# A change to a kernel

A Trainium2 kernel in raw Bass. Each change is traced through the code before it is run; then its result is given, and at the end why.

## The inputs

From the reference program:

~~~python
kernel_name = 'mk_recurrent_d2_jaxref_r8_2d42fd'
~~~

The reference program's inputs, by name, type and shape:

~~~text
L0_attn_in_features: float32 [8, 256, 128]
L0_attn_w_q: float32 [1024, 128]
L0_attn_w_k: float32 [1024, 128]
L0_attn_w_v: float32 [1024, 128]
L0_attn_w_o: float32 [128, 1024]
L0_ffn_wi: float32 [512, 128]
L0_ffn_bi: float32 [512]
L0_ffn_wo: float32 [128, 512]
L0_ffn_bo: float32 [128]
L0_ffn_lora_A: float32 [8, 16, 128]
L0_ffn_lora_B: float32 [8, 512, 16]
L0_ffn_gate_w: float32 [8, 128]
L0_ffn_gate_b: float32 [8]
L1_attn_Wq: float32 [256, 128]
L1_attn_Wk: float32 [256, 128]
L1_attn_Wv: float32 [256, 128]
L1_attn_Wo: float32 [128, 256]
L1_attn_lq1: float32 [16, 8]
L1_attn_lk1: float32 [16, 8]
L1_attn_lq2: float32 [16, 8]
L1_attn_lk2: float32 [16, 8]
L1_attn_rms_scale: float32 [16]
L1_ffn_Wr: float32 [128, 32]
L1_ffn_br: float32 [32]
L1_ffn_Wg_s: float32 [128, 64]
L1_ffn_bg_s: float32 [64]
L1_ffn_Wu_s: float32 [128, 64]
L1_ffn_bu_s: float32 [64]
L1_ffn_Wd_s: float32 [64, 128]
L1_ffn_bd_s: float32 [128]
L1_ffn_Wg: float32 [32, 128, 64]
L1_ffn_bg: float32 [32, 64]
L1_ffn_Wu: float32 [32, 128, 64]
L1_ffn_bu: float32 [32, 64]
L1_ffn_Wd: float32 [32, 64, 128]
L1_ffn_bd: float32 [32, 128]
~~~

## The kernel

This version passes the check below. Parts that the changes do not touch are left out, as marked.

~~~python
from contextlib import ExitStack
import numpy as np
import concourse.bass as bass
from concourse import mybir
ALU = mybir.AluOpType
ACT = mybir.ActivationFunctionType
F32 = mybir.dt.float32
BF16 = mybir.dt.bfloat16
U32 = mybir.dt.uint32
AX = mybir.AxisListType.X
P = 128
D = 128
BATCHES, SEQ = 8, 256
CHUNK = 512
CB = CHUNK // SEQ
TILES = CHUNK // P
CHUNKS = BATCHES * SEQ // CHUNK
EPS = 1e-5
MASKED = -1e30
TWO_ONES = float(np.array([0x3F803F80], np.uint32).view(np.float32)[0])
OT = 1024 // P
E0, R0 = 8, 16
FB = 512 // P
SCALE0 = 1.0 / 32.0
HEADS, DH = 16, 8
HC = 2 * HEADS
DV = 2 * DH
HR = 3
VW1 = 32
SCALE1 = 1.0 / float(np.sqrt(DH))
TERM_PAIRS = 6
TERMS = TERM_PAIRS * DH
TERMS_OF = ((slice(2, 5), slice(0, 6, 5), slice(1, 2)), (slice(0, 3), slice(3, 6, 2), slice(4, 5)))
MROWS = TERMS + 2
KROWS = MROWS + 3
HALF = 64
LAM0 = 0.8
GROUPS = 4
GH = HEADS // GROUPS
GHC = 2 * GH
E1, INNER = 32, 64
PAIRS = E1 // 2
TOPK = 8
QUAD = 32
BLOCKS = SEQ // QUAD
UNITS = 3 * GROUPS
STEPS = PAIRS + 1
FRONT = ("load", "norm0", "scale0", "turn0", "keys0", "router0", "inner0", "scores0", "picks0", "probs0", "hidden0",
         "hidden1", "out0", "back0", "norm1", "scale1", "turn1", "router1", "choose1", "queries1", "keys1", "store", "values1",
         "weights1")
RING = ("turn0", "keys0", "inner0", "scores0", "picks0", "probs0", "hidden0", "hidden1", "out0", "turn1", "router1",
        "queries1", "keys1", "values1", "max", "score", "fin")
BANK4 = ("minus", "values", "weights1", "out1")
def order(text):
    return [tuple(int(x) if x.isdigit() else x for x in token.split("/")) for token in text.split()]
PROGRAM = order("""
    load/0 load/1 norm0/0 scale0/0 turn0/0 norm0/1 keys0/0 router0/0 inner0/0 picks0/0 scale0/1 scores0/0 hidden0/0
# ... lines 58 to 114 left out
TAKERS = [step for step in PROGRAM if step[0] in RING]
USERS4 = [step for step in PROGRAM if step[0] in BANK4]
RANK = {step: n for n, step in enumerate(TAKERS)}
RANK4 = {step: n for n, step in enumerate(USERS4)}
N_WEIGHTS = 11 + 4 + 1 + 4 + P // DV
N_CONSTS = 4
N_MASKS = 10
ROOM_ROWS_IN = 16 * 4
QK_IN = 16 * 2 * 2
MROWS_IN = 16 * 2
N_SETUP_VEC = 6
def build(nc, t):
    with ExitStack() as ctx:
        def sb(name, shape, dt=F32):
            return ctx.enter_context(nc.sbuf_tensor(name, shape, dt))
        def sem(name):
            return ctx.enter_context(nc.semaphore(name))
        pairs = [ctx.enter_context(nc.psum_tensor(f"scores{n}", [P, 2, 512], F32)) for n in range(2)]
        single = [ctx.enter_context(nc.psum_tensor(f"bank{n}", [P, 512], F32)) for n in range(4, 8)]
        bank = [pairs[0][:, 0, :], pairs[0][:, 1, :], pairs[1][:, 0, :], pairs[1][:, 1, :]] + [s[:, :] for s in single]
        ident = sb("ident", [P, P])
        ident_h = sb("ident_h", [P, 3, P], BF16)
        mask_h = sb("mask_h", [P, 3, P], BF16)
        identb, mask_q = ident_h[:, 1, :], mask_h[:, 1, :]
        minus_half = sb("minus_half", [P, HC])
        late_key = sb("late_key", [2, SEQ], BF16)
        early_query = sb("early_query", [2, SEQ], BF16)
        iota8 = sb("iota8", [P, E0])
        mt = sb("mt", [P, P])
        vo = sb("vo", [P, P])
        wi_t = sb("wi_t", [P, 512])
        bi = sb("bi", [P, FB])
        wo_t = sb("wo_t", [P, FB, P])
        bo = sb("bo", [P, 1])
        bo2 = sb("bo2", [P, 1])
        la = sb("la", [P, E0 * R0])
        lb = sb("lb", [P, 512])
        gate_w = sb("gate_w", [P, E0])
        gate_b = sb("gate_b", [P, E0])
        wq1 = sb("wq1", [P, 2 * P])
        wk1 = sb("wk1", [P, 2 * P])
        wv1 = sb("wv1", [P, 2 * P])
        wo1 = sb("wo1", [P, 2, P])
        wo1s = sb("wo1s", [P, 2, P])
        rms_col = sb("rms_col", [P, 1])
        lam_in = sb("lam_in", [P, 4, HEADS * DH])
        lam_e = sb("lam_e", [P, 2, HEADS])
        lam = sb("lam", [P, HEADS])
        lamq = sb("lamq", [P, GROUPS])
        wr = sb("wr", [P, E1])
        br = sb("br", [P, E1])
        wg = sb("wg", [P, E1 * INNER])
        wu = sb("wu", [P, E1 * INNER])
        wd = sb("wd", [P, PAIRS, P])
        bg = sb("bg", [P, PAIRS + 1])
        bgh = sb("bgh", [P, PAIRS + 1])
        bu = sb("bu", [P, PAIRS + 1])
# ... lines 172 to 184 left out
        rl0_of = [sb(f"rl0_{n}", [P, TILES]) for n in range(2)]
        logit_of = [sb(f"logit_{n}", [P, TILES, E0]) for n in range(2)]
        lexp_of = [sb(f"lexp_{n}", [P, TILES, E0 + 2]) for n in range(2)]
        lsum_of = [sb(f"lsum_{n}", [P, TILES]) for n in range(2)]
        top_of = [sb(f"top_{n}", [P, TILES, 8]) for n in range(2)]
        topi_of = [sb(f"topi_{n}", [P, TILES, 8], U32) for n in range(2)]
        topf_of = [sb(f"topf_{n}", [P, TILES, 2]) for n in range(2)]
        pick_of = [sb(f"pick_{n}", [P, 2, TILES, E0]) for n in range(2)]
        hvs_of = [sb(f"hvs_{n}", [P, TILES]) for n in range(2)]
        x1 = sb("x1", [P, 2, TILES, D])
# ... lines 195 to 241 left out
        def tiles(name):
            return [r[name].rearrange("p (c d) -> p c d", c=TILES) for r in room_of]
        def halves(name):
            return [r[name].rearrange("p (j t) -> p j t", j=2) for r in room_of]
        x_of, xn_of, vw_of, tmp0_of, gate0_of = tiles("x"), tiles("xn"), tiles("vw"), tiles("tmp0"), tiles("yk")
        xnt_of, yk_of = ([r[name] for r in room_of] for name in ("xnt", "yk"))
        pt0_of, umt_of, hb_of = halves("pt0"), halves("umt"), halves("hb")
        ha_of = [r["ha"].rearrange("p (f t) -> p f t", f=FB) for r in room_of]
        p0_of = [room[:, 0:2 * CHUNK].rearrange("p (n q) -> p n q", q=SEQ)
                 for room in (gt[:, :, :].rearrange("p n t -> p (n t)"), room_of[1]["ha"], room_of[0]["ha"], room_of[0]["ha"])]
        um_of = [r["hb"].rearrange("p (j c e) -> p j c e", j=2, c=TILES) for r in room_of]
        xn1 = tmp0_of[0]
        kq_room = ha_of[0][:, :, :].rearrange("p f t -> p (f t)").rearrange("p (a c) -> p a c", a=2)
# ... lines 255 to 264 left out
        s_ffn_in = sem("ffn_in")
        s_rooms = sem("rooms")
        s_room_rows = sem("room_rows")
        s_mt_done = sem("mt_done")
        s_vo_done = sem("vo_done")
        s_mt_copied = sem("mt_copied")
        s_vo_copied = sem("vo_copied")
        s_setup_vec = sem("setup_vec")
        s_bo_done = sem("bo_done")
        s_setup_act = sem("setup_act")
        s_lam_exp = sem("lam_exp")
        s_x_in0 = sem("x_in0")
        s_x_in1 = sem("x_in1")
        s_var0 = sem("var0")
        s_rstd0 = sem("rstd0")
        s_power = sem("power")
        s_xn0 = sem("xn0")
        s_xnt_ps = sem("xnt_ps")
        s_xnt_sb = sem("xnt_sb")
        s_yk_ps = sem("yk_ps")
        s_yk_sb = sem("yk_sb")
        s_vw_ps = sem("vw_ps")
        s_vw_sb = sem("vw_sb")
        s_s0_ps = sem("s0_ps")
        s_nb0 = sem("nb0")
        s_p0_done = sem("p0_done")
        s_pt_ps = sem("pt_ps")
        s_pt_sb = sem("pt_sb")
        s_att_ps = sem("att_ps")
        s_logits_ps = sem("logits_ps")
        s_u_ps = sem("u_ps")
        s_lsub = sem("lsub")
        s_lexp_done = sem("lexp_done")
        s_um_done = sem("um_done")
        s_umt_ps = sem("umt_ps")
        s_umt_sb = sem("umt_sb")
        s_inter_ps = [sem("inter_ps_even"), sem("inter_ps_odd")]
        s_inter2_ps = [sem("inter2_ps_even"), sem("inter2_ps_odd")]
        s_ha_done = [sem("ha_done_even"), sem("ha_done_odd")]
        s_hb_done = [sem("hb_done_even"), sem("hb_done_odd")]
        s_hsum_done = [sem("hsum_done_even"), sem("hsum_done_odd")]
        s_zt_ps = sem("zt_ps")
        s_zt_sb = sem("zt_sb")
# ... lines 308 to 349 left out
        s_pk_done = sem("pk_done")
        s_pk_masked = sem("pk_masked")
        s_pv_ps = sem("pv_ps")
        s_oc_done = sem("oc_done")
        s_osq = sem("osq")
        s_ms_done = sem("ms_done")
        s_orms_done = sem("orms_done")
        s_oct_sb = sem("oct_sb")
        s_s1_ps = sem("s1_ps")
        s_s1_read = sem("s1_read")
        s_fth_done = sem("fth_done")
        s_fg_done = sem("fg_done")
        s_fin_ps = sem("fin_ps")
        s_z_read = sem("z_read")
        s_out_done = sem("out_done")
        s_out_stored = sem("out_stored")
        s_dve_link = sem("dve_link")
        s_qk_in = [[s_qk_in00, s_qk_in01], [s_qk_in10, s_qk_in11]]
        s_parts_stored = [s_parts_stored0, s_parts_stored1]
        s_wb_in = [s_wb_in0, s_wb_in1]
        s_x_in = [s_x_in0, s_x_in1]
        PER = dict(x_in=16, var0=1, rstd0=1, xn0=TILES, xnt_ps=1, xnt_sb=1, yk_ps=1, yk_sb=1, vw_ps=1, vw_sb=1,
                   s0_ps=CB, nb0=1, p0_done=TILES, pt_ps=CB, pt_sb=CB, att_ps=1, logits_ps=1, u_ps=1, lsub=1,
                   lexp_done=1, um_done=2, umt_ps=2, umt_sb=2, inter_ps=FB, inter2_ps=FB, ha_done=FB, hb_done=FB,
                   hsum_done=FB, zt_ps=1, zt_sb=1, z_ps=1, z_read=1, th0_done=TILES, var1=1, rstd1=1, xn1_done=TILES, xnt1_ps=1,
                   xnt1_sb=1, router_ps=1, rl_done=1, rexp_done=1, w_done=1, wt_ps=1, wt_sb=1, wt_stored=16,
                   qk_ps=4, qk_rest=4, part1=4, part2=4, part3=4, parts_stored=16 * 6, v_ps=2, v_sb=2,
                   max_ps=CB * UNITS, nmax_done=CB * UNITS, mp_done=CB, mrow_ps=CB, mrow_sb=CB, mrow_in=CB * MROWS_IN,
                   sc_ps=CB * UNITS, pk_done=CB * UNITS, pk_masked=CB * UNITS, pv_ps=CB * GROUPS,
                   oc_done=CB * GROUPS, osq=CB, ms_done=CB, orms_done=CB,
                   oct_sb=CB, s1_ps=1, s1_read=1, fth_done=1, fg_done=1, fin_ps=1, out_done=1, out_stored=16)
        def at(i, name, k):
            return i * PER[name] + k
        def gates(n):
            return n // STEPS * PAIRS + min(n % STEPS, PAIRS)
        def side(c):
            return int(c == 1)
        def pair_of(step):
            if step[0] == "back0":
                return RANK["out0", step[1]] % 2
            return RANK[step] % 2
        def group(c, b, g):
            return (c * CB + b) * GROUPS + g
        def unit(c, b, g, u):
            return 3 * group(c, b, g) + u
        def ring_free(pe, step):
            if RANK[step] < 2:
                return
            kind, c, *rest = TAKERS[RANK[step] - 2]
            if kind == "max":
                pe.wait_ge(s_nmax_done, unit(c, *rest) + 1)
            elif kind == "score":
                pe.wait_ge(s_pk_done, unit(c, *rest) + 1)
            elif kind == "turn0":
                pe.wait_ge(s_xnt_sb, at(c, "xnt_sb", 1))
            elif kind == "keys0":
                pe.wait_ge(s_yk_sb, at(c, "yk_sb", 1))
                pe.wait_ge(s_lsub, at(c, "lsub", 1))
            elif kind == "inner0":
                pe.wait_ge(s_vw_sb, at(c, "vw_sb", 1))
                pe.wait_ge(s_um_done, at(c, "um_done", 2))
            elif kind == "scores0":
                pe.wait_ge(s_p0_done, at(c, "p0_done", TILES))
# ... lines 413 to 434 left out
        def bank4_free(pe, step):
            if RANK4[step] < 1:
                return
            kind, c, *rest = USERS4[RANK4[step] - 1]
            if kind == "minus":
                pe.wait_ge(s_mrow_sb, at(c, "mrow_sb", rest[0] + 1))
            elif kind == "values":
                pe.wait_ge(s_oc_done, group(c, *rest) + 1)
            elif kind == "weights1":
                pe.wait_ge(s_wt_sb, at(c, "wt_sb", 1))
            elif kind == "out1":
                pe.wait_ge(s_s1_read, at(c, "s1_read", 1))
# ... lines 447 to 449 left out
        def _(sp):
            def steps(program):
                for step in program:
# ... lines 453 to 457 left out
                    elif kind == "store":
                        for n in range(2):
                            for a in range(3):
                                done, name = ((s_part1, "part1"), (s_part2, "part2"), (s_part3, "part3"))[a]
                                terms = TERMS_OF[n][a]
                                for f in range(2):
                                    sp.wait_ge(done, at(c, name, 2 * n + f + 1))
                                    dst = t["parts_dram"][c, n, f * 2 * GH:(f + 1) * 2 * GH].rearrange("h m d w t -> (h m d) w t")
                                    src = parts[:, a, 2 * n + f, :].unsqueeze(1)
                                    sp.dma_start(dst[:, terms, :], src.to_broadcast([P, len(range(TERM_PAIRS)[terms]), CHUNK])).then_inc(
                                        s_parts_stored[f], 16)
                    elif kind == "fetch":
# ... lines 470 to 504 left out
            def load(dst, src):
                sp.dma_start(dst, src).then_inc(s_weights_in, 16)
                n_weights[0] += 1
# ... lines 508 to 510 left out
            sp.dma_start(gate_b[:, :], t["gate_b"].partition_broadcast(P)).then_inc(s_early_in, 16)
            sp.dma_start(la[:, :], t["la"]).then_inc(s_early_in, 16)
            sp.dma_start(vo_room, t["wvo"]).then_inc(s_vo_in, 16)
            steps(PROGRAM[1:2])
# ... lines 515 to 532 left out
            for dst, rows in ((qa, early_query), (ka, late_key)):
                for m in range(2):
                    row = m * HALF + TERMS
                    sp.dma_start(dst[row:row + 2, :, :, :].rearrange("r b h q -> r (b h) q"),
                                 rows[:, :].unsqueeze(1).to_broadcast([2, CB * HEADS, SEQ])).then_inc(s_room_rows, 16)
            steps(PROGRAM[2:])
            sp.wait_ge(s_out_stored, at(CHUNKS - 1, "out_stored", 16))
        wall = 16 * N_WEIGHTS
        @block.tensor
        def _(pe):
            mm = nc.tensor.matmul
            def fold(b, room, done):
                for o in range(OT):
                    last = mm(bank[b][:, 0:P], room[:, 0, o * P:(o + 1) * P], room[:, 1, o * P:(o + 1) * P],
                              start=(o == 0), stop=(o == OT - 1))
                last.then_inc(done, 1)
            pe.wait_ge(s_consts_ready, N_CONSTS)
            def front(name, c, pair):
                one, two = pairs[pair][:, 0, :], pairs[pair][:, 1, :]
                if name == "turn0":
                    pe.wait_ge(s_xn0, at(c, "xn0", TILES))
                    for k in range(TILES):
                        last = nc.tensor.transpose(one[:, k * P:(k + 1) * P], xn_of[side(c)][:, k, :], ident[:, :])
                    last.then_inc(s_xnt_ps, 1)
                elif name == "keys0":
                    if c == 0:
                        pe.wait_ge(s_early_in, 16 * 3)
                    pe.wait_ge(s_xnt_sb, at(c, "xnt_sb", 1))
                    for k in range(TILES):
                        last = mm(two[:, k * E0:(k + 1) * E0], xnt_of[side(c)][:, k * P:(k + 1) * P], gate_w[:, :], start=(k == 0), stop=True, skip_group_check=True)
                    last.then_inc(s_logits_ps, 1)
                    if c == 0:
                        pe.wait_ge(s_kq_in, 16)
                        fold(4, kq_room, s_mt_done)
                        pe.wait_ge(s_mt_copied, 1)
                    mm(one, mt[:, :], xnt_of[side(c)][:, :], start=True, stop=True).then_inc(s_yk_ps, 1)
                elif name == "inner0":
                    for k in range(TILES):
                        last = mm(one[:, k * P:(k + 1) * P], xnt_of[side(c)][:, k * P:(k + 1) * P], la[:, :], start=(k == 0), stop=True, skip_group_check=True)
                    last.then_inc(s_u_ps, 1)
                    if c == 0:
                        pe.wait_ge(s_vo_in, 16)
                        fold(5, vo_room, s_vo_done)
                        pe.wait_ge(s_vo_copied, 1)
                    for k in range(TILES):
                        last = mm(two[:, k * P:(k + 1) * P], xnt_of[side(c)][:, k * P:(k + 1) * P], vo[:, :], start=(k == 0), stop=True, skip_group_check=True)
                    last.then_inc(s_vw_ps, 1)
                elif name == "scores0":
                    if c == 0:
                        pe.wait_ge(s_masks_ready, N_MASKS)
                    pe.wait_ge(s_yk_sb, at(c, "yk_sb", 1))
                    for b in range(CB):
                        s = pairs[pair][:, b, :]
                        base = b * SEQ
                        mm(s[:, 0:P], identb, mask_q, start=True, stop=False, skip_group_check=True)
                        mm(s[:, 2 * P:3 * P], identb, mask_q, start=False, stop=False, skip_group_check=True)
                        mm(s[:, 0:P], xnt_of[side(c)][:, base:base + P], yk_of[side(c)][:, base:base + P], start=False, stop=True, skip_group_check=True)
                        mm(s[:, P:3 * P], xnt_of[side(c)][:, base + P:base + SEQ], yk_of[side(c)][:, base:base + SEQ], start=False, stop=True,
                           skip_group_check=True).then_inc(s_s0_ps, 1)
                elif name == "picks0":
                    for j in range(2):
                        pe.wait_ge(s_um_done, at(c, "um_done", j + 1))
                        for k in range(TILES):
                            last = nc.tensor.transpose(pairs[pair][:, j, k * P:(k + 1) * P], um_of[side(c)][:, j, k, :], ident[:, :])
                        last.then_inc(s_umt_ps, 1)
                elif name == "probs0":
                    for b in range(CB):
                        pe.wait_ge(s_p0_done, at(c, "p0_done", 2 * b + 2))
# ... lines 601 to 604 left out
                elif name.startswith("hidden"):
# ... lines 606 to 608 left out
                    for n, f in enumerate(blocks):
                        mm(pairs[pair][:, n, :], wi_t[:, f * P:(f + 1) * P], xnt_of[side(c)][:, :], start=True, stop=False, skip_group_check=True)
                        if f == 0:
                            pe.wait_ge(s_umt_sb, at(c, "umt_sb", 1))
                        mm(pairs[pair][:, n, :], lb[:, f * P:(f + 1) * P], umt_of[side(c)][:, 0, :], start=False, stop=True,
                           skip_group_check=True).then_inc(s_inter_ps[c % 2], 1)
                    for n, f in enumerate(blocks):
                        if f == 0:
                            pe.wait_ge(s_umt_sb, at(c, "umt_sb", 2))
                        pe.wait_ge(s_ha_done[c % 2], at(c // 2, "ha_done", f + 1))
                        mm(pairs[pair][:, n, :], lb[:, f * P:(f + 1) * P], umt_of[side(c)][:, 1, :], start=False, stop=True,
                           skip_group_check=True).then_inc(s_inter2_ps[c % 2], 1)
                elif name == "out0":
                    pe.wait_ge(s_vw_sb, at(c, "vw_sb", 1))
                    for b in range(CB):
                        pe.wait_ge(s_pt_sb, at(c, "pt_sb", b + 1))
                        k = 2 * b
                        mm(one[:, k * P:(k + 1) * P], pt0_of[side(c)][:, b, 0:P], vw_of[side(c)][:, k, :], start=(b == 0), stop=True, skip_group_check=True)
                        mm(one[:, (k + 1) * P:(k + 2) * P], pt0_of[side(c)][:, b, P:2 * P], vw_of[side(c)][:, k, :], start=False, stop=False, skip_group_check=True)
                        last = mm(one[:, (k + 1) * P:(k + 2) * P], pt0_of[side(c)][:, b, 2 * P:3 * P], vw_of[side(c)][:, k + 1, :], start=False, stop=True, skip_group_check=True)
                    last.then_inc(s_att_ps, 1)
                    pe.wait_ge(s_hsum_done[c % 2], at(c // 2, "hsum_done", FB))
                    for f in range(FB):
                        last = mm(two, wo_t[:, f, :], ha_of[side(c)][:, f, :], start=(f == 0), stop=(f == FB - 1), skip_group_check=True)
                    last.then_inc(s_zt_ps, 1)
                elif name == "back0":
                    pe.wait_ge(s_zt_sb, at(c, "zt_sb", 1))
                    for k in range(TILES):
                        last = nc.tensor.transpose(two[:, k * P:(k + 1) * P], hb_of[side(c)][:, 0, k * P:(k + 1) * P], ident[:, :])
                    last.then_inc(s_z_ps, 1)
                elif name == "turn1":
                    pe.wait_ge(s_xn1_done, at(c, "xn1_done", TILES))
                    for k in range(TILES):
                        last = nc.tensor.transpose(one[:, k * P:(k + 1) * P], xn1[:, k, :], ident[:, :])
                    last.then_inc(s_xnt1_ps, 1)
                elif name == "router1":
# ... lines 645 to 647 left out
                    for k in range(TILES):
                        last = mm(one[:, k * E1:(k + 1) * E1], xnt1[:, c % 2, k * P:(k + 1) * P], wr[:, :], start=(k == 0), stop=True, skip_group_check=True)
                    last.then_inc(s_router_ps, 1)
                elif name in ("queries1", "keys1"):
# ... lines 652 to 655 left out
                elif name == "values1":
                    pe.wait_ge(s_xnt1_sb, at(c, "xnt1_sb", 1))
                    for k in range(TILES):
                        last = mm(pairs[pair][:, k // 2, (k % 2) * 2 * P:(k % 2 + 1) * 2 * P], xnt1[:, c % 2, k * P:(k + 1) * P], wv1[:, :],
                                  start=(k % 2 == 0), stop=True, skip_group_check=True)
                        if k % 2:
                            last.then_inc(s_v_ps, 1)
# ... lines 663 to 680 left out
            def up(n):
                c, j = divmod(n, STEPS)
                if j == PAIRS:
                    return
                if n:
                    pe.wait_ge(s_h_done, n)
                mm(bank[6], wu[:, j * P:(j + 1) * P], xnt1[:, c % 2, :], start=True, stop=True).then_inc(s_up_ps, 1)
            def down(n):
                c, j = divmod(n, STEPS)
                pe.wait_ge(s_h_done, n + 1)
                if j == 0:
                    if c:
                        pe.wait_ge(s_fg_done, at(c - 1, "fg_done", 1))
                if j == PAIRS:
                    pe.wait_ge(s_wt_sb, at(c, "wt_sb", 1))
                    m = mm(bank[7], wds[:, :], hs[:, c % 2, :], start=False, stop=True)
                else:
                    m = mm(bank[7], wd[:, j, :], h1[:, n % HR, :], start=(j == 0), stop=False)
                m.then_inc(s_acc_ps, 1)
            def scores(pair, b, row, cols, stat, move, rows, h0, tile0, width, masked):
                per = 512 // cols
                s = [pairs[pair][:, m, :].rearrange("p (h c) -> p h c", c=cols) for m in range(2)]
                if masked:
                    for part in range(2):
                        keys = slice(part * HALF, (part + 1) * HALF)
                        for m in range(2):
                            half = slice(m * HALF, (m + 1) * HALF)
                            mm(s[m][:, :, keys], ident_h[half, 1 - m + part, :],
                               mask_h[half, 1 - m + part, keys].unsqueeze(1).to_broadcast([HALF, per, HALF]),
                               start=(part == 0), stop=False, skip_group_check=True)
                for h in range(per):
                    for m in range(2):
                        half = slice(m * HALF, m * HALF + rows)
                        last = mm(s[m][:, h, :], stat[half, b, h0 + h, row:row + P], move[half, b, h0 + h, tile0:tile0 + width],
                                  start=(h == 0 and not masked), stop=True, skip_group_check=True)
                return last
            for step in PROGRAM:
                kind, c, *rest = step
# ... lines 719 to 741 left out
                elif kind == "minus":
                    b = rest[0]
                    pe.wait_ge(s_mp_done, at(c, "mp_done", b + 1))
                    for q in range(2):
                        last = mm(bank[4][0:3 * HC, q * P:(q + 1) * P],
                                  mparts[:, 2 * b + q, :, :, :].rearrange("p m a h -> p (m a h)"), identb,
                                  start=(q == 0), stop=True, skip_group_check=True)
                    last.then_inc(s_mrow_ps, 1)
                elif kind == "score":
# ... lines 751 to 758 left out
                elif kind == "values":
# ... lines 760 to 765 left out
                    for hh in range(GH):
                        head = g * GH + hh
                        mm(o[32 * hh:32 * hh + 32, :, :], v1[:, 2 * b, head, :], pk0[g % 2][:, 2 * hh:2 * hh + 2, :],
                           start=True, stop=False, skip_group_check=True)
                    pe.wait_ge(s_pk_masked, 3 * n + 3)
                    for hh in range(GH):
                        head = g * GH + hh
                        last = mm(o[32 * hh:32 * hh + 32, :, P:SEQ], v1[:, 2 * b + 1, head, :], pk1[g % 2][:, 2 * hh:2 * hh + 2, :],
                                  start=False, stop=True, skip_group_check=True)
                    last.then_inc(s_pv_ps, 1)
                elif kind == "out1":
# ... lines 777 to 786 left out
        def _(act):
            A = nc.scalar.activation
            def front(name, c, pair):
                if name == "scale0":
                    act.wait_ge(s_rstd0, at(c, "rstd0", 1))
                    for k in range(TILES):
                        A(xn_of[side(c)][:, k, :], x_of[side(c)][:, k, :], ACT.Identity, bias=shift_of[side(c)][:, k:k + 1],
# ... lines 794 to 796 left out
                        act.wait_ge(s_xnt1_ps, c)
                    act.wait_ge(s_rstd1, at(c, "rstd1", 1))
                    for k in range(TILES):
                        A(xn1[:, k, :], x1[:, c % 2, k, :], ACT.Identity, bias=shift_of[side(c)][:, k:k + 1],
                          scale=rstd_of[side(c)][:, k:k + 1]).then_inc(s_xn1_done, 1)
                elif name == "turn0":
                    act.wait_ge(s_xnt_ps, at(c, "xnt_ps", 1))
                    A(xnt_of[side(c)][:, :], pairs[pair][:, 0, :], ACT.Copy).then_inc(s_xnt_sb, 1)
                elif name == "keys0":
                    if c == 0:
                        act.wait_ge(s_mt_done, 1)
                        A(mt[:, :], bank[4][:, 0:P], ACT.Copy).then_inc(s_mt_copied, 1)
                    act.wait_ge(s_yk_ps, at(c, "yk_ps", 1))
                    A(yk_of[side(c)][:, :], pairs[pair][:, 0, :], ACT.Copy).then_inc(s_yk_sb, 1)
                elif name == "router0":
                    act.wait_ge(s_lsub, at(c, "lsub", 1))
                    A(lexp_of[side(c)][:, :, :], lexp_of[side(c)][:, :, :], ACT.Exp).then_inc(s_lexp_done, 1)
                elif name == "inner0":
                    if c == 0:
                        act.wait_ge(s_vo_done, 1)
                        A(vo[:, :], bank[5][:, 0:P], ACT.Copy).then_inc(s_vo_copied, 1)
                    act.wait_ge(s_vw_ps, at(c, "vw_ps", 1))
                    A(vw_of[side(c)][:, :, :], pairs[pair][:, 1, :].rearrange("p (c d) -> p c d", d=D), ACT.Copy).then_inc(s_vw_sb, 1)
                elif name == "scores0":
                    act.wait_ge(s_nb0, at(c, "nb0", 1))
                    for k in range(TILES):
                        w = P if k % 2 == 0 else SEQ
                        o = 0 if k % 2 == 0 else P
                        A(p0_of[c][:, k, 0:w], pairs[pair][:, k // 2, o:o + w], ACT.Exp, bias=nbias0_of[side(c)][:, k:k + 1], scale=SCALE0,
                          accum_out=l0_of[side(c)][:, k:k + 1]).then_inc(s_p0_done, 1)
                elif name == "picks0":
                    for j in range(2):
                        act.wait_ge(s_umt_ps, at(c, "umt_ps", j + 1))
                        A(umt_of[side(c)][:, j, :], pairs[pair][:, j, :], ACT.Copy).then_inc(s_umt_sb, 1)
                elif name == "probs0":
                    for b in range(CB):
                        act.wait_ge(s_pt_ps, at(c, "pt_ps", b + 1))
                        A(pt0_of[side(c)][:, b, :], pairs[pair][:, b, 0:3 * P], ACT.Copy).then_inc(s_pt_sb, 1)
                elif name.startswith("hidden"):
                    if c == 0 and name == "hidden0":
                        act.wait_ge(s_ffn_in, 16 * 5)
                    for n in range(2):
                        f = 2 * int(name[6:]) + n
                        act.wait_ge(s_inter_ps[c % 2], at(c // 2, "inter_ps", f + 1))
# ... lines 841 to 856 left out
                elif name == "turn1":
                    act.wait_ge(s_xnt1_ps, at(c, "xnt1_ps", 1))
                    if c >= 2:
# ... lines 860 to 862 left out
                        act.wait_ge(s_v_ps, at(c - 2, "v_ps", 2))
                    A(xnt1[:, c % 2, :], pairs[pair][:, 0, :], ACT.Copy).then_inc(s_xnt1_sb, 1)
                elif name == "router1":
                    act.wait_ge(s_rl_done, at(c, "rl_done", 1))
                    A(rexp[:, :, :], rlog[:, :, :], ACT.Exp, scale=-1.0).then_inc(s_rexp_done, 1)
                elif name in ("queries1", "keys1"):
# ... lines 869 to 872 left out
                    for f in range(2):
                        act.wait_ge(s_qk_ps, at(c, "qk_ps", first + f + 1))
                        A(parts[:, 0, first + f, :], pairs[pair][:, f, :], ACT.Copy).then_inc(s_part1, 1)
                    for f in range(2):
                        act.wait_ge(s_qk_rest, at(c, "qk_rest", first + f + 1))
                        A(parts[:, 1, first + f, :], qkf[:, first + f, :], ACT.Copy).then_inc(s_part2, 1)
                elif name == "values1":
                    if c:
# ... lines 881 to 883 left out
                    for n in range(2):
                        act.wait_ge(s_v_ps, at(c, "v_ps", n + 1))
                        A(v1[:, 2 * n:2 * n + 2, :, 0:DV].rearrange("p c h d -> p (c h) d"),
                          pairs[pair][:, n, :].rearrange("p (g d) -> p g d", d=DV), ACT.Copy).then_inc(s_v_sb, 1)
                elif name == "weights1":
                    if c >= 2:
                        act.wait_ge(s_acc_ps, (c - 1) * STEPS)
                        act.wait_ge(s_wt_stored, at(c - 2, "wt_stored", 16))
                    act.wait_ge(s_wt_ps, at(c, "wt_ps", 1))
                    A(hs[INNER:INNER + E1, c % 2, :], bank[4][0:E1, :], ACT.Copy).then_inc(s_wt_sb, 1)
            for step in PROGRAM:
                kind, c, *rest = step
# ... lines 896 to 911 left out
                elif kind == "minus":
                    b = rest[0]
                    act.wait_ge(s_mrow_ps, at(c, "mrow_ps", b + 1))
                    A(mrows[:, b * SEQ:(b + 1) * SEQ], bank[4][0:3 * HC, 0:SEQ], ACT.Copy).then_inc(s_mrow_sb, 1)
                elif kind == "score":
                    b, g, u = rest
# ... lines 918 to 936 left out
        def _(pool):
            def const(ins):
                ins.then_inc(s_consts_ready, 1)
            def mask(ins):
                ins.then_inc(s_masks_ready, 1)
            const(pool.iota(iota8[:, :], pattern=[[1, E0]], base=0, channel_multiplier=0, allow_small_or_imprecise_dtypes=True))
            const(pool.memset(minus_half[:, :], -0.5))
            const(pool.memset(ident[:, :], 0.0))
# ... lines 945 to 969 left out
            for step in PROGRAM:
                kind, c, *rest = step
                if kind == "norm0":
                    pool.wait_ge(s_var0, at(c, "var0", 1))
                    pw(rstd_of[side(c)][:, :], vare_of[side(c)][:, :], minus_half[:, 0:TILES], ALU.pow).then_inc(s_power, 1)
                    pool.wait_ge(s_power, powers[0])
# ... lines 976 to 1017 left out
        def _(dve):
            V = nc.vector
            count = [0]
            def link(ins):
                count[0] += 1
                ins.then_inc(s_dve_link, 1)
                dve.wait_ge(s_dve_link, count[0])
            def setup(ins):
                ins.then_inc(s_setup_vec, 1)
# ... lines 1027 to 1046 left out
            def statistics(c, src, var_ready):
                for k in range(TILES):
                    ins = V.bn_stats(stats_of[side(c)][:, k, :], src[:, k, :])
                link(ins)
                for k in range(TILES):
                    ins = V.bn_aggr(mv_of[side(c)][:, k, :], stats_of[side(c)][:, k, :])
                link(ins)
                V.tensor_scalar(less_of[side(c)][:, :], mv_of[side(c)][:, :, 0], -1.0, None, ALU.mult)
                V.tensor_scalar(vare_of[side(c)][:, :], mv_of[side(c)][:, :, 1], EPS, None, ALU.add).then_inc(var_ready, 1)
            def wide(ap, n):
                return ap.unsqueeze(2).to_broadcast([P, ap.shape[1], n])
            def front(name, c, pair):
                one, two = pairs[pair][:, 0, :], pairs[pair][:, 1, :]
                if name == "norm0":
                    dve.wait_ge(s_x_in[c % 2], at(c // 2, "x_in", 16))
                    if c >= 2:
                        dve.wait_ge(s_xn1_done, at(2 * (c - 2), "xn1_done", TILES))
                    statistics(c, x_of[side(c)], s_var0)
                elif name == "keys0":
                    if c == 0:
                        dve.wait_ge(s_early_in, 16 * 3)
                    dve.wait_ge(s_logits_ps, at(c, "logits_ps", 1))
                    link(V.tensor_tensor(logit_of[side(c)][:, :, :], two[:, 0:TILES * E0].rearrange("p (c e) -> p c e", e=E0),
                                         gate_b[:, :].unsqueeze(1).to_broadcast([P, TILES, E0]), ALU.add))
                    for k in range(TILES):
                        ins = V.max(top_of[side(c)][:, k, :], logit_of[side(c)][:, k, :])
                    link(ins)
                    V.tensor_tensor(lexp_of[side(c)][:, :, E0:], top_of[side(c)][:, :, 0:2],
                                    top_of[side(c)][:, :, 0:1].to_broadcast([P, TILES, 2]), ALU.subtract)
                    V.tensor_tensor(lexp_of[side(c)][:, :, 0:E0], logit_of[side(c)][:, :, :],
                                    top_of[side(c)][:, :, 0:1].to_broadcast([P, TILES, E0]), ALU.subtract).then_inc(s_lsub, 1)
                elif name == "router0":
                    for k in range(TILES):
                        ins = V.max_index(topi_of[side(c)][:, k, :], top_of[side(c)][:, k, :], logit_of[side(c)][:, k, :])
                    link(ins)
                    link(V.tensor_copy(topf_of[side(c)][:, :, :], topi_of[side(c)][:, :, 0:2]))
                    for j in range(2):
                        ins = V.tensor_tensor(pick_of[side(c)][:, j, :, :], iota8[:, :].unsqueeze(1).to_broadcast([P, TILES, E0]),
                                              topf_of[side(c)][:, :, j:j + 1].to_broadcast([P, TILES, E0]), ALU.is_equal)
                    link(ins)
                    link(V.tensor_tensor(pick_of[side(c)][:, 1, :, :], pick_of[side(c)][:, 1, :, :], pick_of[side(c)][:, 0, :, :], ALU.subtract))
                elif name == "inner0":
                    dve.wait_ge(s_u_ps, at(c, "u_ps", 1))
                    for j in range(2):
                        V.tensor_tensor(um_of[side(c)][:, j, :, :].rearrange("p c (e r) -> p (c e) r", r=R0),
                                        one.rearrange("p (g r) -> p g r", r=R0),
                                        wide(pick_of[side(c)][:, j, :, :].rearrange("p c e -> p (c e)"), R0), ALU.mult).then_inc(s_um_done, 1)
                    dve.wait_ge(s_lexp_done, at(c, "lexp_done", 1))
                    V.reduce_sum(lsum_of[side(c)][:, :], lexp_of[side(c)][:, :, 0:E0], AX)
                    link(V.tensor_tensor(hvs_of[side(c)][:, :], lexp_of[side(c)][:, :, E0], lexp_of[side(c)][:, :, E0 + 1], ALU.add))
                    link(V.reciprocal(lsum_of[side(c)][:, :], lsum_of[side(c)][:, :]))
                    link(V.scalar_tensor_tensor(out=hvs_of[side(c)][:, :], in0=hvs_of[side(c)][:, :], scalar=0.5, in1=lsum_of[side(c)][:, :],
                                                op0=ALU.mult, op1=ALU.mult))
                elif name == "scores0":
                    for b in range(CB):
                        dve.wait_ge(s_s0_ps, at(c, "s0_ps", b + 1))
                        V.tensor_reduce(nmax0_of[side(c)][:, 2 * b:2 * b + 1], pairs[pair][:, b, 0:P], AX, ALU.max, negate=True)
                        ins = V.tensor_reduce(nmax0_of[side(c)][:, 2 * b + 1:2 * b + 2], pairs[pair][:, b, P:3 * P], AX, ALU.max, negate=True)
                    link(ins)
                    V.tensor_scalar(nbias0_of[side(c)][:, :], nmax0_of[side(c)][:, :], SCALE0, None, ALU.mult).then_inc(s_nb0, 1)
                elif name == "hidden0" and c == 0:
                    dve.wait_ge(s_ffn_in, 16 * 5)
                    V.tensor_scalar(bo2[:, :], bo[:, :], 2.0, None, ALU.mult).then_inc(s_bo_done, 1)
                elif name == "out0":
                    dve.wait_ge(s_p0_done, at(c, "p0_done", TILES))
                    link(V.reciprocal(rl0_of[side(c)][:, :], l0_of[side(c)][:, :]))
                    link(V.tensor_tensor(rl0_of[side(c)][:, :], rl0_of[side(c)][:, :], hvs_of[side(c)][:, :], ALU.mult))
                    dve.wait_ge(s_att_ps, at(c, "att_ps", 1))
                    link(V.tensor_tensor(tmp0_of[side(c)][:, :, :], one.rearrange("p (c d) -> p c d", d=D), wide(rl0_of[side(c)][:, :], D), ALU.mult))
                elif name == "back0":
                    dve.wait_ge(s_th0_done, at(c, "th0_done", TILES))
                    V.tensor_tensor(gate0_of[side(c)][:, :, :], two.rearrange("p (c d) -> p c d", d=D), tmp0_of[side(c)][:, :, :], ALU.mult).then_inc(s_z_read, 1)
                    dve.wait_ge(s_z_read, at(c, "z_read", 1))
                    link(V.scalar_tensor_tensor(out=gate0_of[side(c)][:, :, :], in0=xn_of[side(c)][:, :, :], scalar=1.0, in1=gate0_of[side(c)][:, :, :],
# ... lines 1121 to 1124 left out
                elif name == "router1":
                    if c == 0:
                        dve.wait_ge(s_weights_in, wall)
                    dve.wait_ge(s_router_ps, at(c, "router_ps", 1))
                    V.tensor_tensor(rlog[:, :, :], one[:, 0:TILES * E1].rearrange("p (c e) -> p c e", e=E1),
                                    br[:, :].unsqueeze(1).to_broadcast([P, TILES, E1]), ALU.add).then_inc(s_rl_done, 1)
                elif name == "choose1":
                    dve.wait_ge(s_rexp_done, at(c, "rexp_done", 1))
# ... lines 1133 to 1144 left out
                    link(V.reciprocal(wsum[:, :], wsum[:, :]))
                    V.tensor_tensor(wtok[:, :, :], wtok[:, :, :], wide(wsum[:, :], E1), ALU.mult).then_inc(s_w_done, 1)
                elif name in ("queries1", "keys1"):
                    first = 0 if name == "queries1" else 2
# ... lines 1149 to 1171 left out
            for step in PROGRAM:
# ... lines 1173 to 1196 left out
                elif kind == "back":
# ... lines 1198 to 1202 left out
                    link(V.reciprocal(rl1[:, :], blocks[:, :, DV]))
                    V.tensor_tensor(blocks[:, BLOCKS:, 0:DV], blocks[:, BLOCKS:, 0:DV], wide(rl1[:, BLOCKS:], DV), ALU.mult)
                    link(V.tensor_tensor(o1[:, :, :], blocks[:, 0:BLOCKS, 0:DV], wide(rl1[:, 0:BLOCKS], DV), ALU.mult))
                    dst = oc[:, 2 * b:2 * b + 2, :].rearrange("p s (n r) -> p s n r", r=QUAD)[:, g // 2, :, g % 2 * DV:g % 2 * DV + DV]
                    V.scalar_tensor_tensor(out=dst, in0=blocks[:, BLOCKS:, 0:DV], scalar=lamq[:, g:g + 1], in1=o1[:, :, :],
# ... lines 1208 to 1215 left out
                elif kind == "turn":
# ... lines 1217 to 1223 left out
                    link(V.tensor_tensor(on[:, :, :].rearrange("p q (h d) -> p (q h) d", d=DV),
                                         oc[:, k, :].rearrange("p q (h d) -> p (q h) d", d=DV),
                                         wide(orms[:, b, :, :].rearrange("p q h -> p (q h)"), DV), ALU.mult))
                    V.transpose(oct_[:, :, b * SEQ:(b + 1) * SEQ], on[:, :, :]).then_inc(s_oct_sb, 1)
                elif kind == "end":
# ... lines 1229 to 1241 left out
def l0_and_l1_kernel(nc, a, out):
    t = dict(a)
    t["out"] = out
    t["parts_dram"] = nc.dram_tensor("parts_scratch", (CHUNKS, 2, HEADS, 2, DH, TERM_PAIRS, CHUNK), BF16, kind="Internal").ap()
    t["wt_dram"] = nc.dram_tensor("wt_scratch", (CHUNKS, E1, CHUNK), F32, kind="Internal").ap()
    build(nc, t)
def kernel(**inputs):
# ... lines 1249 to 1253 left out
    def rows(w, n):
        return w.reshape(n, -1, w.shape[1]).transpose(1, 0, 2)
# ... lines 1256 to 1283 left out
    for name, x in a.items():
        x = _np.ascontiguousarray(x)
        arrays[f"in_{name}"] = x
        aps[name] = nc.dram_tensor(f"in_{name}", x.shape, _mybir.dt.from_np(x.dtype), kind="ExternalInput").ap()
    out = nc.dram_tensor("out", (CHUNKS, P, TILES, D), _mybir.dt.float32, kind="ExternalOutput").ap()
# ... lines 1289 to 1293 left out
~~~

## The check

Each version is built for the chip and then run in the instruction-level simulator with its race detector on. The run must end, and the outputs must be finite and agree with the reference within bounds. A version can fail by a data race, a semaphore race, a deadlock, NaN or inf, wrong values, a read of memory that it has not written, or a refusal by the build. The simulator fills memory that was never written with NaN and refuses most reads of bytes that still belong to an earlier tile. The race detector takes semaphore waits and drains, with what follows from them, as order. Queue order serves between TensorE's matmuls and transposes, except in the row-tile case below; on another engine it does not order a compute instruction's write after an earlier compute instruction's read, whatever the distance. It also counts as data races, when nothing orders them, two engines on one PSUM bank and 32-partition quadrant, reads included; two matmuls from different row tiles of one tiling mode into one bank and quadrant; and two Pool instructions in which different Q7 cores both read or both write the same 16 partitions, the cores being counted from each operand's start partition. A wait on an engine's compute instruction covers its earlier compute instructions. Most reads of SBUF or PSUM bytes last written under another tensor's name are refused, padding included.

## Change 1, to the kernel above

~~~diff
--- before.py
+++ after.py
@@ -141,13 +141,13 @@
         early_query = sb("early_query", [2, SEQ], BF16)
         iota8 = sb("iota8", [P, E0])
         mt = sb("mt", [P, P])
-        vo = sb("vo", [P, P])
+        lavo = sb("lavo", [P, 2 * P])
+        la, vo = lavo[:, 0:P], lavo[:, P:2 * P]
         wi_t = sb("wi_t", [P, 512])
         bi = sb("bi", [P, FB])
         wo_t = sb("wo_t", [P, FB, P])
         bo = sb("bo", [P, 1])
         bo2 = sb("bo2", [P, 1])
-        la = sb("la", [P, E0 * R0])
         lb = sb("lb", [P, 512])
         gate_w = sb("gate_w", [P, E0])
         gate_b = sb("gate_b", [P, E0])
@@ -283,7 +283,6 @@
         s_xnt_sb = sem("xnt_sb")
         s_yk_ps = sem("yk_ps")
         s_yk_sb = sem("yk_sb")
-        s_vw_ps = sem("vw_ps")
         s_vw_sb = sem("vw_sb")
         s_s0_ps = sem("s0_ps")
         s_nb0 = sem("nb0")
@@ -368,7 +367,7 @@
         s_parts_stored = [s_parts_stored0, s_parts_stored1]
         s_wb_in = [s_wb_in0, s_wb_in1]
         s_x_in = [s_x_in0, s_x_in1]
-        PER = dict(x_in=16, var0=1, rstd0=1, xn0=TILES, xnt_ps=1, xnt_sb=1, yk_ps=1, yk_sb=1, vw_ps=1, vw_sb=1,
+        PER = dict(x_in=16, var0=1, rstd0=1, xn0=TILES, xnt_ps=1, xnt_sb=1, yk_ps=1, yk_sb=1, vw_sb=1,
                    s0_ps=CB, nb0=1, p0_done=TILES, pt_ps=CB, pt_sb=CB, att_ps=1, logits_ps=1, u_ps=1, lsub=1,
                    lexp_done=1, um_done=2, umt_ps=2, umt_sb=2, inter_ps=FB, inter2_ps=FB, ha_done=FB, hb_done=FB,
                    hsum_done=FB, zt_ps=1, zt_sb=1, z_ps=1, z_read=1, th0_done=TILES, var1=1, rstd1=1, xn1_done=TILES, xnt1_ps=1,
@@ -388,6 +387,8 @@
             if step[0] == "back0":
                 return RANK["out0", step[1]] % 2
             return RANK[step] % 2
+        def inner(pair):
+            return pairs[pair][:, :, :].rearrange("p n (k s) -> p (n k) s", s=2 * P)
         def group(c, b, g):
             return (c * CB + b) * GROUPS + g
         def unit(c, b, g, u):
@@ -567,16 +568,15 @@
                         pe.wait_ge(s_mt_copied, 1)
                     mm(one, mt[:, :], xnt_of[side(c)][:, :], start=True, stop=True).then_inc(s_yk_ps, 1)
                 elif name == "inner0":
-                    for k in range(TILES):
-                        last = mm(one[:, k * P:(k + 1) * P], xnt_of[side(c)][:, k * P:(k + 1) * P], la[:, :], start=(k == 0), stop=True, skip_group_check=True)
-                    last.then_inc(s_u_ps, 1)
                     if c == 0:
                         pe.wait_ge(s_vo_in, 16)
                         fold(5, vo_room, s_vo_done)
+                    if c == 0:
                         pe.wait_ge(s_vo_copied, 1)
                     for k in range(TILES):
-                        last = mm(two[:, k * P:(k + 1) * P], xnt_of[side(c)][:, k * P:(k + 1) * P], vo[:, :], start=(k == 0), stop=True, skip_group_check=True)
-                    last.then_inc(s_vw_ps, 1)
+                        last = mm(inner(pair)[:, k, :], xnt_of[side(c)][:, k * P:(k + 1) * P], lavo[:, :],
+                                  start=(k % 2 == 0), stop=True, skip_group_check=True)
+                    last.then_inc(s_u_ps, 1)
                 elif name == "scores0":
                     if c == 0:
                         pe.wait_ge(s_masks_ready, N_MASKS)
@@ -815,8 +815,8 @@
                     if c == 0:
                         act.wait_ge(s_vo_done, 1)
                         A(vo[:, :], bank[5][:, 0:P], ACT.Copy).then_inc(s_vo_copied, 1)
-                    act.wait_ge(s_vw_ps, at(c, "vw_ps", 1))
-                    A(vw_of[side(c)][:, :, :], pairs[pair][:, 1, :].rearrange("p (c d) -> p c d", d=D), ACT.Copy).then_inc(s_vw_sb, 1)
+                    act.wait_ge(s_u_ps, at(c, "u_ps", 1))
+                    A(vw_of[side(c)][:, :, :], inner(pair)[:, :, P:2 * P], ACT.Copy).then_inc(s_vw_sb, 1)
                 elif name == "scores0":
                     act.wait_ge(s_nb0, at(c, "nb0", 1))
                     for k in range(TILES):
@@ -1088,9 +1088,9 @@
                 elif name == "inner0":
                     dve.wait_ge(s_u_ps, at(c, "u_ps", 1))
                     for j in range(2):
-                        V.tensor_tensor(um_of[side(c)][:, j, :, :].rearrange("p c (e r) -> p (c e) r", r=R0),
-                                        one.rearrange("p (g r) -> p g r", r=R0),
-                                        wide(pick_of[side(c)][:, j, :, :].rearrange("p c e -> p (c e)"), R0), ALU.mult).then_inc(s_um_done, 1)
+                        V.tensor_tensor(um_of[side(c)][:, j, :, :].rearrange("p c (e r) -> p c e r", r=R0),
+                                        inner(pair)[:, :, 0:P].rearrange("p c (e r) -> p c e r", r=R0),
+                                        pick_of[side(c)][:, j, :, :].unsqueeze(3).to_broadcast([P, TILES, E0, R0]), ALU.mult).then_inc(s_um_done, 1)
                     dve.wait_ge(s_lexp_done, at(c, "lexp_done", 1))
                     V.reduce_sum(lsum_of[side(c)][:, :], lexp_of[side(c)][:, :, 0:E0], AX)
                     link(V.tensor_tensor(hvs_of[side(c)][:, :], lexp_of[side(c)][:, :, E0], lexp_of[side(c)][:, :, E0 + 1], ALU.add))
~~~

### Trace

1. The diff, hunk by hunk.
 - Hunk 1: `vo` and `la` stop being tensors. One tensor `lavo` [P, 256] fp32 holds `la` in columns 0-127 and `vo` in columns 128-255.
 - Hunk 2: the semaphore `s_vw_ps` goes.
 - Hunk 3: the `vw_ps` entry of `PER` goes.
 - Hunk 4: `inner(pair)` views a PSUM pair as [P, 4, 256].
 - Hunk 5 (TensorE `inner0`): two sets of four 128-column matmuls become four of 256 columns. The `fold` and its wait move ahead of them. One increment of `s_u_ps` remains.
 - Hunk 6 (ScalarE `inner0`): the wait becomes `s_u_ps`, and the read becomes `inner(pair)[:, :, P:2 * P]`.
 - Hunk 7 (VectorE `inner0`): it reads `inner(pair)[:, :, 0:P]` with 4-D patterns.

2. Does every byte of `lavo` have a writer before its first read? SP runs `sp.dma_start(la[:, :], t["la"])` into columns 0-127, width E0*R0 = 8*16 = 128, which equals P. ScalarE runs `A(vo[:, :], bank[5][:, 0:P], ACT.Copy).then_inc(s_vo_copied, 1)` into columns 128-255. In keys0/0 TensorE waits `s_early_in` for 16 * 3, the semaphore that the `la` load raises, and in inner0/0 it waits `s_vo_copied` for 1. Both writes go to the tensor `lavo`, the name the matmul reads, and their columns are disjoint. Size is unchanged: 1024 bytes against 512 + 512. The indexing `la[:, :]` on a slice is ordinary. Nothing is left unwritten.

3. Can the moved fold close a cycle of waits? TensorE in inner0/0 waits `s_vo_in` for 16, folds into bank 5, raises `s_vo_done`, then waits `s_vo_copied`. ScalarE waits `s_vo_done` for 1, copies and raises `s_vo_copied` before it waits for `s_u_ps`. So ScalarE does not need `s_u_ps` to let TensorE proceed. VectorE waits for `s_u_ps` and supplies nothing to the fold in the printed lines. The order is the old one with the `la` matmuls later, so no cycle arises there.

4. Matmul shapes. `pairs[pair]` is [P, 2, 512], and `"p n (k s) -> p (n k) s"` with s = 256 gives k = 2 per bank. The strides are 512 for n and 256 for k, so they merge into one dim of 4 with step 256.
 - k = 0: bank one, columns 0-255, start=True.
 - k = 1: bank one, columns 256-511, start=False.
 - k = 2: bank two, columns 0-255, start=True.
 - k = 3: bank two, columns 256-511, start=False.
 The Trainium skill's page on PSUM says that a first matmul clears the bits of the whole 2 KiB bank and a later one overwrites where its bit is clear. The k = 1 and k = 3 matmuls therefore overwrite. Each output is 1 KiB within one bank. Inside a 256-column block, 0-127 holds x·la and 128-255 holds x·vo, the halves that the readers take.

5. Semaphore counts. `s_u_ps` rises once per chunk, on the k = 3 matmul. `at(c, "u_ps", 1)` is 1 for c = 0, 2 for c = 1 and 4 for c = 3, so the counts agree. TensorE matmuls complete in program order, so the increment covers all four. The removed wait was ScalarE's on `s_vw_ps`; the new wait on `s_u_ps` covers the same products. `ring_free` for a previous "inner0" still waits for both `s_vw_sb` and `s_um_done` at 2, so both readers finish before reuse of the pair.

6. Are the VectorE operands legal and equal in shape? Output: `um_of[..][:, j]` [P, 4, 128] viewed as [P, 4, 8, 16]. Input 0: [P, 4, 8, 16] from PSUM with steps 256, 16, 1. Input 1: pick [P, 4, 8] with a broadcast step of 0 over 16. Only one tensor input is in PSUM. The values match the old product: tile c, expert e, rank r. ScalarE's input is [P, 4, 128], as is `vw_of`. These shapes close.

7. Which engine reads which bank? Before the change VectorE read `one` (bank 0 of the pair) and ScalarE read `pairs[pair][:, 1, :]` (bank 1). Now VectorE's `[:, :, 0:P]` covers k = 0, 1 in the first bank and k = 2, 3 in the second. ScalarE's `[:, :, P:2 * P]` covers columns 128-255 and 384-511 of the same two banks. Both use all 128 partitions, hence all four quadrants. Is there an order between them?

8. For chunk 0, ScalarE runs `act.wait_ge(s_u_ps, at(c, "u_ps", 1))`, value 1, and then the copy. VectorE runs `dve.wait_ge(s_u_ps, at(c, "u_ps", 1))`, value 1, and then two `tensor_tensor` reads. The same matmul releases both. An order would take ScalarE waiting on `s_um_done`, or VectorE waiting on `s_vw_sb`, ahead of these reads. Neither printed `inner0` branch has one. VectorE's next wait, `s_lexp_done`, comes after its two reads and points at the ScalarE router0 instruction, which precedes the copy in PROGRAM (router0/0, then inner0/0). ScalarE's indirect dependence on `s_um_done`, through `s_umt_ps`, belongs to picks0, after inner0. TensorE's waits on both in `ring_free` join them only afterwards.

9. Could an earlier wait serve instead? The waits before inner0 are older than `s_u_ps` and cannot cover a read that starts after it. The pages say that any two different engines on one bank and quadrant collide, reads against reads and disjoint columns included. The check counts this as a data race. Chunks 1, 2 and 3 repeat it, because `pair_of` picks one pair for both engines.

10. Remaining place: unseen lines might still name `s_vw_ps`. Printed `ring_free` uses `s_vw_sb`, and nothing shown names the removed semaphore. No verdict rests on that.

11. Weighing: data placement, accumulation bits, counts and progress all hold. The fault is that ScalarE's `vw` copy and VectorE's `um` products now both touch both banks of the pair with no order between them. It is present from inner0/0 on every schedule, before any output could differ. The forecast is a data race by PSUM bank conflict.

Verdict before the run: it fails with a data race (chance of passing: 3 in 100).

### Result

The version failed with a data race.

~~~text
PsumBankConflict: PSUM bank conflict (core 0): Activation READ(scores0) and the earlier DVE READ(scores0) both use PSUM bank 0, partitions 0-31, and nothing orders them: the earlier instruction is DVE instruction #37 and engine Activation is only synchronized with DVE instructions through #27.
Prior Instruction I-5065 : DVE TensorTensor out=[dt.float32@hb_set+512:[[1024, 128], [1, 512]]] in=[dt.float32@scores0_set:[[1024, 128], [256, 4], [1, 128]], dt.float32@pick_0_set+32:[[64, 128], [1, 32], [0, 16]]] op=AluOpType.mult  update:S[um_done]++1
Current Instruction I-3585 : ACT Activation wait:S[u_ps]>=1 out=[dt.float32@vw_set:[[512, 128], [1, 512]]] in=[dt.float32@scores0_set+128:[[1024, 128], [256, 4], [1, 128]], 0, 1, 0] func=ActivationFunctionType.Copy  update:S[vw_sb]++1
~~~

## Trying a fix

Step 8 already found this. DVE instruction #37 is the j = 1 product (`hb_set+512`, `pick_0_set+32`); the Activation waiting for `S[u_ps]>=1` is the `vw` copy. ScalarE is synchronized only through #27, so its copy must wait for both products.

~~~diff
--- before.py
+++ after.py
@@ -817,4 +817,5 @@
                         A(vo[:, :], bank[5][:, 0:P], ACT.Copy).then_inc(s_vo_copied, 1)
                     act.wait_ge(s_u_ps, at(c, "u_ps", 1))
+                    act.wait_ge(s_um_done, at(c, "um_done", 2))
                     A(vw_of[side(c)][:, :, :], inner(pair)[:, :, P:2 * P], ACT.Copy).then_inc(s_vw_sb, 1)
                 elif name == "scores0":
~~~

The count 2c + 2 covers both VectorE products of chunk c, so the copy follows them in both banks. Those products need `s_u_ps` and earlier steps, not this copy, so no cycle appears in the printed lines. `s_vo_copied` is raised before the new wait. The remaining risk is a left-out VectorE wait on a later ScalarE step, or another fault hidden by the first; both look unlikely. Chance of passing: 93 in 100.

The patched version passed the check.

The passing run confirms that the added wait closes the conflict and, under the check, brings no cycle and no second fault; the patched version was not run on a chip. It cures the fault by real order and keeps the 256-column matmuls. Given up is the overlap of copy and products. "must wait for both products" is too strong: step 8 names the opposite wait too. The forecast rests partly on left-out lines.

## Why change 1 failed

The check and the Trainium skill's PSUM page give the rule: two engines on one bank and quadrant need an order, reads and disjoint columns included. Separate banks for the u and vw products protected these reads before the change. On a chip, that page reports `PSUM_COLLISION` and mostly wrong data for ScalarE and VectorE reads that overlap in time. This kernel was not run on one.

The trace in hindsight. The forecast was right, and the deciding steps 7 and 8 hold. Recounted, the ranks are turn0/0 = 0, keys0/0 = 1, inner0/0 = 2, which gives pair 0, the `scores0` tensor named. Step 9's claim that chunks 1, 2 and 3 "repeat it" was not run on the failing version, since the check stopped at the first conflict. Step 10 rests partly on left-out lines about `s_vw_ps`; that the failing version built and ran to this message, and that the patched version passed, settles the doubt. The patched version's pass also settles step 3's doubt about a cycle.

To carry over. When a change puts accesses of two engines into one PSUM bank, reads and disjoint columns included, list bank and quadrant for each access. Where both are shared, look for a semaphore wait, or a chain of waits, that orders one access after the other; a common wait on the matmul does not.
